# A change to a kernel

A Trainium2 kernel in raw Bass. Each change is traced through the code before it is run; then its result is given, and at the end why.

## The inputs

From the reference program:

~~~python
kernel_name = 'mk_seq_preln_d1_jaxref_r4_40e712'
~~~

The reference program's inputs, by name, type and shape:

~~~text
L0_attn_x: float32 [8, 512, 256]
L0_attn_ln1_w: float32 [256]
L0_attn_ln1_b: float32 [256]
L0_attn_q_w: float32 [64, 256]
L0_attn_q_b: float32 [64]
L0_attn_k_w: float32 [64, 256]
L0_attn_k_b: float32 [64]
L0_attn_v_w: float32 [256, 256]
L0_attn_v_b: float32 [256]
L0_attn_o_w: float32 [256, 256]
L0_attn_o_b: float32 [256]
L0_attn_ln2_w: float32 [256]
L0_attn_ln2_b: float32 [256]
L0_attn_f1_w: float32 [1024, 256]
L0_attn_f1_b: float32 [1024]
L0_attn_f2_w: float32 [256, 1024]
L0_attn_f2_b: float32 [256]
L0_ffn_W_fc: float32 [1024, 256]
L0_ffn_ln_w: float32 [1024]
L0_ffn_ln_b: float32 [1024]
L0_ffn_W_proj: float32 [256, 1024]
~~~

## The kernel

This version passes the check below. Parts that the changes do not touch are left out, as marked.

~~~python
from contextlib import ExitStack
import concourse.bass as bass
from concourse import mybir
F32 = mybir.dt.float32
F32R = mybir.dt.float32r
ALU = mybir.AluOpType
ACT = mybir.ActivationFunctionType
AXX = mybir.AxisListType.X
P = 128
LN_EPS = 1e-5
ATTN_EPS = 1e-6
ABSMEAN_EPS = 1e-6
def later(g, n):
    return not isinstance(g, int) or g >= n
def build(nc, x, ln1_w, ln1_b, q_w, q_b, k_w, k_b, v_w, v_b, o_w, o_b, ln2_w, ln2_b, f1_w, f1_b,
          f2_w, f2_b, fc_w, ln3_w, ln3_b, pj_w, out):
    G, N, D = x.shape
    FQ = q_w.shape[0]
    H = f1_w.shape[0]
    T = N // P
# ... lines 21 to 28 left out
    with ExitStack() as ctx:
        def sb(name, shape, dt=F32):
            return ctx.enter_context(nc.sbuf_tensor(name, shape, dt))
# ... lines 32 to 63 left out
        xa = sb("xa", [P, T, D])
# ... lines 65 to 82 left out
        hr = [sb("h_hi", [P, 3, N], F32R), sb("h_lo", [P, 3, N], F32R)]
        h3 = sb("h3", [P, KH, N])
        sums = sb("sums", [P, 5, N])
        sq, hsum, sqsum = sums[:, 0:2], sums[:, 2], sums[:, 3]
        gr = [sb("g_hi", [P, 2, N], F32R), sb("g_lo", [P, 2, N], F32R)]
        bn = [sb(f"bn{n}", [P, T, 6]) for n in range(3)]
        mv = [sb(f"mv{n}", [P, T, 2]) for n in range(3)]
# ... lines 90 to 95 stand in the diff
        qk_raw = hring[:, 0, 0:D]
        wv_raw = hring[:, 1, :].rearrange("p (k d) -> p k d", k=KD)
        wo_raw = hring[:, 2, :].rearrange("p (k d) -> p k d", k=KD)
        woT = v32
        vec_rows, late_rows = z[0:5, 0, 0:P], z[0:26, 1, 0:P]
# ... lines 101 to 110 left out
        names = """x_loaded rows_loaded late_rows_loaded ln1b_loaded ln2b_loaded ob_loaded qk_raw_loaded
            v_raw_loaded f1_raw_loaded f2_raw_loaded fc_raw_loaded pj_raw_loaded consts_memset consts_ready
            vec_t vec_ready late_vec_t late_vec_ready dots_done bias_done vb_wide_ready qkT_done
            wqk_hi_ready wqk_ready woT_done woT_ready wvo_done wvo_hi_ready wvo_ready bvo_done bvo_ready
            f1T_done wf1_hi_ready f2T_done wf2_hi_ready abs_summed abs_tot_done theta_ready fc_low fc_tern
            pj_low pj_tern fcT_done wfc_ready pjT_done wpj_ready ln3_hi_ready ln3_lo_ready f1_scaled
            f1_summed wf1_staged wf2_staged w_lo_ready cpj_done rows_ready select_ready rows_spread
            cpj_ready v_ones_ready ln1_bn ln1_mv ln1_ve ln1_rs u_ready tu_done u_hi u_lo qk_done qk_minmax
# ... lines 119 to 125 stand in the diff
        s = {n: sem(n) for n in names}
        block = ctx.enter_context(nc.Block())
        def steps(engine, first, step, last):
            first()
            step(1)
# ... lines 131 to 135 left out
        def groups(i):
            g = [i + 1, i, i - 1, i - 2]
            if not isinstance(i, int):
                return g
            return [n if 0 <= n < G else None for n in g]
        def is_step(i, n):
            return isinstance(i, int) and i == n
# ... lines 143 to 146 left out
        def following(i):
            return i + 2 if not isinstance(i, int) or i + 2 < G else None
        @block.sync
        def _(sp):
            def load_rows(rows, column, done):
                for src, c in rows:
                    n = src.shape[0] // P
                    sp.dma_start(column[c:c + n, :], src.rearrange("(r p) -> r p", p=P)).then_inc(s[done], 16)
            def load_wide(dst, src, done):
                sp.dma_start(dst, src.rearrange("(r d) -> r d", r=1).to_broadcast([P, D])).then_inc(s[done], 16)
# ... lines 157 to 173 left out
            def load_x(g):
                offset = sp.snap(g * (N * D)) if not isinstance(g, int) else g * N * D
                if not isinstance(g, int):
                    n1_count, xpb_count = sp.snap(4 * g), sp.snap(g + 0)
                sp.wait_ge(s["n1_ready"], 4 * g if isinstance(g, int) else n1_count)
                sp.wait_ge(s["xpb_ready"], g if isinstance(g, int) else xpb_count)
                sp.dma_start(x_sb[:], group_rows(x_flat, offset)).then_inc(s["x_loaded"], 16)
            def store(g):
                offset = sp.snap(g * (N * D)) if not isinstance(g, int) else g * N * D
# ... lines 183 to 202 left out
        def _(pe):
# ... lines 204 to 207 left out
            def flip(src, banks, k):
                for t in range(T):
                    mm = pe.transpose(banks[:, t * P:(t + 1) * P], src[:, t, k * P:(k + 1) * P], ident[:])
# ... lines 211 to 241 left out
            def prep_f1(n):
                k, half = n // 2, n % 2
                b = bank[("f0", "f1")[half]]
                if n == 0:
                    pe.wait_ge(s["f1_raw_loaded"], 16)
                    pe.wait_ge(s["late_vec_ready"], 1)
                if n >= 2:
                    pe.wait_ge(s["wf1_staged"], n - 1)
                for m in range(4):
                    mm = pe.transpose(b[:, m * P:(m + 1) * P], f1_raw[:, 4 * half + m, k * P:(k + 1) * P], ident[:])
                mm.then_inc(s["f1T_done"], 1)
            def prep_f2(n):
                b = bank[("y0", "y1")[n % 2]]
                if n == 0:
                    pe.wait_ge(s["f2_raw_loaded"], 16)
                    pe.wait_ge(s["woT_ready"], 1)
                if n == 1:
                    pe.wait_ge(s["wvo_ready"], 1)
                if n >= 2:
                    pe.wait_ge(s["wf2_staged"], n - 1)
                for q in range(4):
                    k, e = 2 * n + q // 2, q % 2
                    mm = pe.transpose(b[:, q * P:(q + 1) * P], f2_raw[:, e, k * P:(k + 1) * P], ident[:])
                mm.then_inc(s["f2T_done"], 1)
            def prep_theta():
                pe.wait_ge(s["abs_summed"], 8)
                pe.wait_ge(s["z2_lo"], 2)
                pe.matmul(bank["p1"][:, 0:8], mean_w[:], abs_sum[:], start=True, stop=True).then_inc(s["abs_tot_done"], 1)
            def prep_fc(n):
                k, half = n // 2, n % 2
                b = bank[("p0", "p1")[half]]
                if n == 0:
                    pe.wait_ge(s["fc_tern"], 1)
                    pe.wait_ge(s["xa_ready"], 4)
# ... lines 276 to 294 left out
            def prep_cpj(k):
                if k == 0:
# ... lines 297 to 299 left out
                    pe.wait_ge(s["xa_ready"], 4)
# ... lines 301 to 309 left out
            def tu(g, k, pj):
# ... lines 311 to 313 left out
                if k == 0 and later(g, 1):
                    pe.wait_ge(s["z2_lo"], 2 * (g - 1) + 1)
# ... lines 316 to 320 left out
            def qk_proj(g):
                if g is None:
                    return
                pe.wait_ge(s["u_lo"], 2 * g + 2)
# ... lines 325 to 331 left out
            def v_proj(g, half, fc):
# ... lines 333 to 336 left out
                if fc is not None:
                    pe.wait_ge(s["z3_lo"], 2 * fc + half + 1)
# ... lines 339 to 363 left out
            def attend(g, t, pj):
# ... lines 365 to 381 left out
                elif t == 0:
                    pe.wait_ge(s["xa_ready"], 4 * (g - 1) + 4)
                elif t == 1:
                    pe.wait_ge(s["z2_lo"], 2 * (g - 1) + 2)
                elif t == 3:
                    pe.wait_ge(s["xa_ready"], 4 * g + 1)
# ... lines 388 to 392 left out
            def tz2(g, k):
                if g is None:
                    return
                pe.wait_ge(s["z2_ready"], 4 * g + 4)
                pe.wait_ge(s["xa_ready"], 4 * g + (3 if k == 0 else 2))
                flip(z, bank[("x", "p1")[k]], k).then_inc(s["tz2_done"], 1)
            def f1(g, m):
                if g is None:
                    return
                if m == 0:
                    pe.wait_ge(s["z2_lo"], 2 * g + 2)
                    pe.wait_ge(s["z2_hi"], 2 * g + 2)
# ... lines 405 to 407 left out
                if later(g, 1) or m >= 2:
                    pe.wait_ge(s["h_gelu"], 8 * g + m - 1)
# ... lines 410 to 413 left out
            def f2(g, k):
                if g is None:
                    return
                if k == 0:
                    if later(g, 1):
                        pe.wait_ge(s["y_ready"], 2 * (g - 1) + 2)
# ... lines 420 to 422 left out
                pe.wait_ge(s["h_lo_odd" if k % 2 else "h_lo_even"], 4 * g + k // 2 + 1)
                pe.wait_ge(s["h_hi_ready"], 8 * g + k + 1)
# ... lines 425 to 428 left out
                mm.then_inc(s["f2_step"], 1)
            def tz3(g, k, at, pj):
                if g is None:
                    return
                pe.wait_ge(s["z3_ready"], 4 * g + 4)
                if at is not None and k == 0:
                    pe.wait_ge(s["qk_minmax"], 2 * at + 2)
                elif at is not None:
                    pe.wait_ge(s["u_lo"], 2 * at + 2)
                elif k == 0 and later(g, G - 1):
                    pe.wait_ge(s["z3_lo"], 2 * (g - 1) + 1)
                elif k == 0:
                    pe.wait_ge(s["z2_lo"], 2 * (g + 1) + 1)
                else:
                    pe.wait_ge(s["h3_gelu"], 8 * pj + 8)
                flip(z, bank[("x", "c")[k]], k).then_inc(s["tz3_done"], 1)
            def fc_up(g, m, at, pj):
                if g is None:
                    return
                if m == 0:
                    pe.wait_ge(s["z3_lo"], 2 * g + 2)
                    pe.wait_ge(s["z3_hi"], 2 * g + 2)
# ... lines 451 to 454 left out
                if is_step(g, G - 1):
                    if m in (1, 2):
                        pe.wait_ge(s["h_gelu"], 8 * g + m + 6)
# ... lines 458 to 469 left out
            def proj(g, k, ml):
                if g is None:
                    return
                if k == 0:
                    if isinstance(g, int) and g == 0:
                        pe.wait_ge(s["wpj_ready"], 4)
                    if ml is not None:
                        pe.wait_ge(s["xa_ready"], 4 * ml + 4)
                        pe.wait_ge(s["z2_lo"], 2 * ml + 2)
# ... lines 479 to 489 left out
            def moment(g, n, fc):
                if g is None:
                    return
                if n == 0:
# ... lines 494 to 496 left out
                    elif is_step(g, G - 2):
                        pe.wait_ge(s["hsum_step"], 7 * g + 7)
                        pe.wait_ge(s["z3_lo"], 2 * fc + 1)
                    else:
                        pe.wait_ge(s["hsum_step"], 7 * g + 7)
                        pe.wait_ge(s["h3_gelu"], 8 * fc + 1)
                if n == T:
                    pe.wait_ge(s["sqsum_step"], 7 * g + 7)
                src, t, column = (hsum, n, T + n) if n < T else (sqsum, n - T, n - T)
# ... lines 506 to 519 left out
            def step(i):
                at, ml, fc, pj = groups(i)
                tu(at, 0, pj); tu(at, 1, pj); f1(ml, 0); proj(pj, 0, ml); f1(ml, 1); qk_proj(at); f1(ml, 2)
                f1(ml, 3); proj(pj, 1, ml); f2(ml, 0); tz3(fc, 0, at, pj); tz3(fc, 1, at, pj); f2(ml, 1)
                proj(pj, 2, ml); v_proj(at, 0, fc); proj(pj, 3, ml); f1(ml, 4); v_proj(at, 1, fc); f1(ml, 5)
                scores(at, 0); f1(ml, 6); f2(ml, 2); fc_up(fc, 0, at, pj); proj(pj, 4, ml); moment(pj, 0, fc)
                proj(pj, 5, ml); moment(pj, 1, fc); moment(pj, 2, fc); scores(at, 1); moment(pj, 3, fc)
                moment(pj, 4, fc); moment(pj, 5, fc); proj(pj, 6, ml); moment(pj, 6, fc); proj(pj, 7, ml)
                moment(pj, 7, fc); f2(ml, 3); f1(ml, 7); fc_up(fc, 1, at, pj); f2(ml, 4); fc_up(fc, 2, at, pj)
                attend(at, 0, pj); attend(at, 1, pj); fc_up(fc, 3, at, pj); attend(at, 2, pj)
                fc_up(fc, 4, at, pj); attend(at, 3, pj); fc_up(fc, 5, at, pj); f2(ml, 5); fc_up(fc, 6, at, pj)
                f2(ml, 6); fc_up(fc, 7, at, pj); tz2(at, 0); tz2(at, 1); f2(ml, 7)
# ... lines 532 to 557 left out
        def _(act):
# ... lines 559 to 561 left out
            def prep_wqk():
                act.wait_ge(s["qkT_done"], 1)
                act.wait_ge(s["vec_ready"], 1)
                for k in range(KD):
                    act.activation(wqk[0][:, k, :], bank["p1"][:, k * P:(k + 1) * P], ACT.Copy,
                                   scale=ln1w_c[:, k:k + 1]).then_inc(s["wqk_hi_ready"], 1)
            def prep_wvo():
                act.wait_ge(s["wvo_done"], 1)
                act.wait_ge(s["vec_ready"], 1)
                for k in range(KD):
                    act.activation(wvo[0][:, k, :], bank["y1"][:, k * D:(k + 1) * D], ACT.Copy,
                                   scale=ln1w_c[:, k:k + 1]).then_inc(s["wvo_hi_ready"], 1)
# ... lines 574 to 576 left out
            def stage(b, n, scale, staged):
# ... lines 578 to 582 left out
                act.activation(hring[:, n % 3, :], b[:], ACT.Copy, scale=scale).then_inc(s[staged], 1)
            def prep_f1(n):
                k, half = n // 2, n % 2
                act.wait_ge(s["f1T_done"], n + 1)
                if n == 0:
                    act.wait_ge(s["late_vec_ready"], 1)
                act.activation(wf1[0][:, k, half * 512:(half + 1) * 512], bank[("f0", "f1")[half]][:], ACT.Copy,
                               scale=ln2w_c[:, k:k + 1]).then_inc(s["wf1_hi_ready"], 1)
                stage(bank[("f0", "f1")[half]], n, ln2w_c[:, k:k + 1], "wf1_staged")
            def prep_f2(n):
                act.wait_ge(s["f2T_done"], n + 1)
                act.activation(wf2[0][:, 2 * n:2 * n + 2, :].rearrange("p k d -> p (k d)"),
                               bank[("y0", "y1")[n % 2]][:], ACT.Copy).then_inc(s["wf2_hi_ready"], 1)
                stage(bank[("y0", "y1")[n % 2]], 4 + n, 1.0, "wf2_staged")
            def prep_f1_bias():
                act.wait_ge(s["f1_scaled"], 1)
                for m in range(KH):
                    act.activation(f1_raw[:, m, :], f1_raw[:, m, :], ACT.Copy,
                                   accum_out=dots[:, m:m + 1]).then_inc(s["f1_summed"], 1)
            def prep_abs(n):
                if n == 0:
                    act.wait_ge(s["fc_raw_loaded"], 16)
                if n == 4:
                    act.wait_ge(s["pj_raw_loaded"], 16)
                if n:
                    act.wait_ge(s["abs_summed"], n)
                act.activation(abs_out[:], h3[:, n, :], ACT.Abs,
                               accum_out=abs_sum[:, n:n + 1]).then_inc(s["abs_summed"], 1)
# ... lines 611 to 642 left out
            def qk_h(g):
                if g is None:
                    return
                act.wait_ge(s["qk_ready"], g + 1)
                if later(g, 1):
                    act.wait_ge(s["s_done"], 3 * (g - 1) + 3)
                act.activation(q_stack[0:FQ, :], qk[0:FQ, :], ACT.Copy).then_inc(s["qk_hi_ready"], 1)
                act.activation(k_stack[FQ:P, :], qk[FQ:P, :], ACT.Copy).then_inc(s["qk_hi_ready"], 1)
                act.activation(k_stack[0:FQ, :], qk[FQ:P, :], ACT.Copy).then_inc(s["qk_hi_ready"], 1)
# ... lines 652 to 658 left out
            def a_off(g, j):
                if g is None:
                    return
                if j == 0 and later(g, 1):
                    act.wait_ge(s["av_done"], 4 * (g - 1) + 4)
                w = N - (j + 1) * P
                act.wait_ge(s["a_hi_diag"], 4 * g + (j + 1 if j < 2 else 4))
# ... lines 666 to 671 stand in the diff
                if k == 0 and later(g, 1):
                    act.wait_ge(s["f1_done"], 8 * (g - 1) + 8)
                act.wait_ge(s["tz2_done"], 2 * g + k + 1)
                act.activation(z2T[0][:, k, :], bank[("x", "p1")[k]][:], ACT.Copy).then_inc(s["z2_hi"], 1)
            def gelu(g, m):
                if g is None:
                    return
                act.wait_ge(s["f1_done"], 8 * g + m + 1)
                if m >= 3:
                    act.wait_ge(s["h_lo_odd" if (m - 3) % 2 else "h_lo_even"], 4 * g + (m - 3) // 2 + 1)
                elif later(g, 1):
                    act.wait_ge(s["h_lo_odd"], 4 * g)
                    act.wait_ge(s["h_lo_even"], 4 * g)
                if m == 0 and isinstance(g, int) and g == 0:
                    act.wait_ge(s["bias_done"], 3)
                if m < 3 and isinstance(g, int) and g == 0:
                    act.wait_ge(s["w_lo_ready"], 8)
                act.activation(hring[:, m % 3, :], bank[("f0", "f1")[m % 2]][:], ACT.Gelu,
                               bias=f1_bias[:, m:m + 1]).then_inc(s["h_gelu"], 1)
            def h_hi(g, m):
                if g is None:
                    return
                act.wait_ge(s["h_gelu"], 8 * g + m + 1)
                if later(g, 1) or m >= 3:
                    act.wait_ge(s["f2_step"], 8 * g + (m - 2 if m >= 3 else 0))
                act.activation(hr[0][:, m % 3, :], hring[:, m % 3, :], ACT.Copy).then_inc(s["h_hi_ready"], 1)
            def z3_hi(g, k):
                if g is None:
                    return
                if k == 0 and later(g, 1):
                    act.wait_ge(s["fc_done"], 8 * (g - 1) + 8)
                act.wait_ge(s["tz3_done"], 2 * g + k + 1)
                act.activation(z3T[0][:, k, :], bank[("x", "c")[k]][:], ACT.Copy).then_inc(s["z3_hi"], 1)
            def gelu3(g, m):
                if g is None:
                    return
                act.wait_ge(s["fc_done"], 8 * g + m + 1)
                if later(g, 1):
                    act.wait_ge(s["g_lo_ready"], 8 * (g - 1) + m + 1)
                    act.wait_ge(s["g_hi_ready"], 8 * (g - 1) + m + 1)
                    act.wait_ge(s["sq_ready"], 8 * (g - 1) + m + 1)
                    act.wait_ge(s["hsum_step"], 7 * (g - 1) + max(m, 1))
                act.activation(h3[:, m, :], fc_bank(g, m)[:], ACT.Gelu).then_inc(s["h3_gelu"], 1)
            def g_hi(g, m):
                if g is None:
                    return
                act.wait_ge(s["h3_gelu"], 8 * g + m + 1)
                if later(g, 1) or m >= 2:
                    act.wait_ge(s["pj_step"], 8 * g + (m - 1 if m >= 2 else 0))
                act.activation(gr[0][:, m % 2, :], h3[:, m, :], ACT.Copy,
                               scale=ln3w_c[:, m:m + 1]).then_inc(s["g_hi_ready"], 1)
            def square(g, m):
                if g is None:
                    return
                act.wait_ge(s["h3_gelu"], 8 * g + m + 1)
                if later(g, 1) or m >= 2:
                    act.wait_ge(s["sqsum_step"], 7 * g + (max(m - 2, 1) if m >= 2 else 0))
                act.activation(sq[:, m % 2, :], h3[:, m, :], ACT.Square).then_inc(s["sq_ready"], 1)
            def first():
# ... lines 731 to 756 stand in the diff
                gelu3(G - 2, 1); h_hi(G - 1, 5); square(G - 2, 1); gelu3(G - 2, 2); gelu(G - 1, 6)
# ... lines 758 to 764 stand in the diff
                square(G - 1, 3); square(G - 1, 4); gelu3(G - 1, 6); g_hi(G - 1, 2); square(G - 1, 5)
                g_hi(G - 1, 3); gelu3(G - 1, 7); square(G - 1, 6); g_hi(G - 1, 4); square(G - 1, 7)
                g_hi(G - 1, 5); g_hi(G - 1, 6); g_hi(G - 1, 7)
            steps(act, first, step, last)
        @block.vector
        def _(dve):
# ... lines 771 to 782 left out
            def prep_dots():
                dve.wait_ge(s["vec_ready"], 1)
                dve.wait_ge(s["ln1b_loaded"], 16)
                for n, (src, col) in enumerate(((qk_raw, 10), (wv_raw[:, 0, :], 8), (wv_raw[:, 1, :], 9))):
# ... lines 787 to 789 left out
                    dve.tensor_tensor_reduce(dot_out, src, ln1b_b, 1.0, 0.0, ALU.mult, ALU.add,
# ... lines 791 to 795 left out
                for k in range(KD):
                    dve.tensor_scalar(vb_wide[:, k, :], mean_w[:], 0.0, vb_full[:, k:k + 1],
                                      ALU.mult, ALU.add).then_inc(s["vb_wide_ready"], 1)
            def prep_wqk():
                dve.wait_ge(s["wqk_hi_ready"], 2)
                for k in range(KD):
                    mm = dve.scalar_tensor_tensor(wqk[1][:, k, :], bank["p1"][:, k * P:(k + 1) * P],
                                                  ln1w_c[:, k:k + 1], wqk[0][:, k, :].bitcast(F32),
                                                  ALU.mult, ALU.subtract)
                mm.then_inc(s["wqk_ready"], 1)
            def prep_wvo():
                dve.wait_ge(s["wvo_hi_ready"], 2)
                for k in range(KD):
                    mm = dve.scalar_tensor_tensor(wvo[1][:, k, :], bank["y1"][:, k * D:(k + 1) * D],
                                                  ln1w_c[:, k:k + 1], wvo[0][:, k, :].bitcast(F32),
                                                  ALU.mult, ALU.subtract)
                mm.then_inc(s["wvo_ready"], 1)
            def prep_f1_bias():
                dve.wait_ge(s["f1_summed"], KH)
                dve.wait_ge(s["late_vec_ready"], 1)
                dve.tensor_tensor(f1_bias[:], dots[:, 0:KH], f1b_c, ALU.add).then_inc(s["bias_done"], 1)
            def prep_theta():
# ... lines 818 to 821 left out
                dve.tensor_scalar(theta[:, 0:2], abs_tot[:], 0.5 * H / (H * D), 0.5 * ABSMEAN_EPS,
                                  ALU.mult, ALU.add).then_inc(s["theta_ready"], 1)
                dve.wait_ge(s["theta_ready"], 2)
                dve.tensor_scalar(theta[:, 2:4], theta[:, 0:2], -1.0, None, ALU.mult).then_inc(s["theta_ready"], 1)
# ... lines 826 to 837 left out
            def prep_select():
# ... lines 839 to 842 left out
                for r in range(2):
                    dve.tensor_scalar(row_select[:, r, :], mean_w[0:4, :], float(H), dots[0:4, 8 + r:9 + r],
                                      ALU.mult, ALU.mult).then_inc(s["select_ready"], 1)
            def prep_ln3():
                dve.wait_ge(s["ln3_hi_ready"], 2)
                for c, src in enumerate((ln3w_c, ln3b_c)):
                    dve.tensor_tensor(ln3_split[:, :, 2 + c], src, ln3_split[:, :, c].bitcast(F32),
                                      ALU.subtract).then_inc(s["ln3_lo_ready"], 1)
            def stats(n, src, t, ready):
                dve.bn_stats(bn[n][:, t, :], src[:, t, :]).then_inc(s[f"ln{n + 1}_bn"], 1)
            def aggregate(n, g):
# ... lines 854 to 856 left out
                dve.tensor_scalar(fence[:], mean_w[:, 0:1], 1.0, None, ALU.mult)
                for t in range(T):
                    dve.bn_aggr(mv[n][:, t, :], bn[n][:, t, :]).then_inc(s[f"ln{n + 1}_mv"], 1)
                dve.wait_ge(s[f"ln{n + 1}_mv"], 4 * g + 4)
                dve.tensor_scalar(ve[n][:, 0, :], mv[n][:, :, 1], 1.0, LN_EPS, ALU.mult, ALU.add).then_inc(s[f"ln{n + 1}_ve"], 1)
                if n == 0:
                    dve.tensor_scalar(ve[n][:, 1, :], mv[n][:, :, 1], 1.0 + LN_EPS, LN_EPS * LN_EPS,
                                      ALU.mult, ALU.add).then_inc(s["ln1_ve"], 1)
            def normalise(dst, src, n, t, row, ready):
                dve.tensor_scalar(dst[:, t, :], src[:, t, :], mv[n][:, t, 0:1], rs[n][:, row, t:t + 1],
                                  ALU.subtract, ALU.mult).then_inc(s[ready], 1)
# ... lines 868 to 876 left out
            def ln1_u(g):
                if g is None:
                    return
                dve.wait_ge(s["ln1_rs"], g + 1)
                if later(g, 1):
                    dve.wait_ge(s["tu_done"], 2 * (g - 1) + 2)
                for t in range(T):
                    normalise(u, x_sb, 0, t, 1, "u_ready")
            def n1(g):
                if g is None:
# ... lines 887 to 892 stand in the diff
            def lo_part(dst, b, hi, ready):
                dve.tensor_tensor(dst, b, hi.bitcast(F32), ALU.subtract).then_inc(s[ready], 1)
            def u_lo(g, k):
                if g is None:
                    return
                dve.wait_ge(s["u_hi"], 2 * g + k + 1)
                lo_part(uT[1][:, k, :], bank[("x", "c")[k]][:], uT[0][:, k, :], "u_lo")
            def qk_mm(g, pj):
                if g is None:
                    return
                dve.wait_ge(s["qk_done"], g + 1)
                if pj is not None and later(pj, 1):
                    dve.wait_ge(s["out_stored"], 16 * pj)
                if later(g, 1):
                    dve.wait_ge(s["qk_lo_ready"], 2 * (g - 1) + 2)
                    dve.wait_ge(s["qk_hi_ready"], 3 * (g - 1) + 3)
                dve.tensor_scalar(qk_exp, bank["x"][:], qk_bias[:], 0.0, ALU.add, ALU.min).then_inc(s["qk_minmax"], 1)
                dve.tensor_scalar(qk, bank["x"][:], qk_bias[:], 0.0, ALU.add, ALU.max).then_inc(s["qk_minmax"], 1)
# ... lines 911 to 918 left out
            def v_sum(g, half):
# ... lines 920 to 922 left out
                if half == 0 and isinstance(g, int) and g == 0:
# ... lines 924 to 931 left out
            def a_split(g, half):
# ... lines 933 to 935 left out
                for j, b, c0, n in tiles:
# ... lines 937 to 939 left out
                    dve.tensor_tensor(a[0][:, j, 0:P], bank[b][:, c0:c0 + P], mask[:],
                                      ALU.mult).then_inc(s["a_hi_diag"], 1)
# ... lines 942 to 947 left out
            def attn_out(g, t):
# ... lines 949 to 958 left out
                dve.scalar_tensor_tensor(xa[:, t, :], bank[b][:, 0:D], rden[:, t:t + 1], xa[:, t, :],
                                         ALU.mult, ALU.add).then_inc(s["xa_ready"], 1)
            def ln2_part(g, t):
                if g is None:
                    return
                dve.wait_ge(s["xa_ready"], 4 * g + t + 1)
                stats(1, xa, t, None)
            def ln2_end(g):
                if g is None:
                    return
# ... lines 969 to 984 stand in the diff
                dve.wait_ge(s["z2_hi"], 2 * g + k + 1)
                lo_part(z2T[1][:, k, :], bank[("x", "p1")[k]][:], z2T[0][:, k, :], "z2_lo")
            def h_lo(g, m):
                if g is None:
                    return
                dve.wait_ge(s["h_hi_ready"], 8 * g + m + 1)
                if later(g, 1) or m >= 3:
                    dve.wait_ge(s["f2_step"], 8 * g + (m - 2 if m >= 3 else 0))
                dve.tensor_tensor(hr[1][:, m % 3, :], hring[:, m % 3, :], hr[0][:, m % 3, :].bitcast(F32),
                                  ALU.subtract).then_inc(s["h_lo_odd"], 1)
            def y_sum(g, h):
                if g is None:
                    return
                if h == 0:
                    dve.wait_ge(s["f2_step"], 8 * g + 8)
# ... lines 1000 to 1005 stand in the diff
                if g is None:
                    return
                dve.wait_ge(s["y_ready"], 2 * g + h + 1)
                for t in (2 * h, 2 * h + 1):
                    stats(2, y, t, None)
            def ln3_end(g):
                if g is None:
                    return
# ... lines 1014 to 1028 stand in the diff
                dve.wait_ge(s["z3_hi"], 2 * g + k + 1)
                lo_part(z3T[1][:, k, :], bank[("x", "c")[k]][:], z3T[0][:, k, :], "z3_lo")
            def g_lo(g, m):
                if g is None:
                    return
                dve.wait_ge(s["g_hi_ready"], 8 * g + m + 1)
                if later(g, 1) or m >= 2:
                    dve.wait_ge(s["pj_step"], 8 * g + (m - 1 if m >= 2 else 0))
                dve.wait_ge(s["h3_gelu"], 8 * g + m + 1)
                dve.scalar_tensor_tensor(gr[1][:, m % 2, :], h3[:, m, :], ln3w_c[:, m:m + 1],
                                         gr[0][:, m % 2, :].bitcast(F32), ALU.mult, ALU.subtract).then_inc(s["g_lo_ready"], 1)
# ... lines 1040 to 1047 left out
            def var_eps(g):
# ... lines 1049 to 1054 left out
                dve.tensor_scalar(neg_mu[:], b[:, T:2 * T], -1.0, None, ALU.mult).then_inc(s["moments"], 1)
                dve.wait_ge(s["moments"], 3 * g + 1)
                dve.tensor_tensor(mu_sq[:], neg_mu[:], neg_mu[:], ALU.mult).then_inc(s["moments"], 1)
# ... lines 1058 to 1061 left out
            def correct(g):
# ... lines 1063 to 1065 left out
                dve.tensor_tensor(neg_mu_rs[:], neg_mu[:], rs[3][:, 0, :], ALU.mult).then_inc(s["scale_ready"], 1)
                dve.wait_ge(s["scale_ready"], g + 1)
                dve.wait_ge(s["yc_ready"], g + 1)
                for t in range(T):
                    dve.scalar_tensor_tensor(yc[:, t, :], csum_b, neg_mu_rs[:, t:t + 1], yc[:, t, :],
                                             ALU.mult, ALU.add).then_inc(s["corrected"], 1)
            def output(g, at):
# ... lines 1073 to 1078 left out
                elif later(g, 1):
                    dve.wait_ge(s["out_stored"], 16 * g)
                for t in range(T):
                    dve.scalar_tensor_tensor(out_sb[:, t, :], bank[("p0", "p1")[t // 2]][:, (t % 2) * D:(t % 2 + 1) * D],
                                             rs[3][:, 0, t:t + 1], yc[:, t, :], ALU.mult, ALU.add).then_inc(s["out_ready"], 1)
            def first():
                consts(); ln1_stats(0); prep_vec(); ln1_u(0); prep_dots(); prep_late_vec(); n1(0); u_lo(0, 0)
# ... lines 1086 to 1116 stand in the diff
                g_lo(G - 1, 4); g_lo(G - 1, 5); var_eps(G - 1); g_lo(G - 1, 6); g_lo(G - 1, 7); correct(G - 1)
                output(G - 1, None)
            steps(dve, first, step, last)
        @block.gpsimd
        def _(pool):
# ... lines 1122 to 1138 left out
            def prep_f1_bias():
                pool.wait_ge(s["f1T_done"], 4)
                pool.wait_ge(s["ln2b_loaded"], 16)
                pool.tensor_tensor(f1_raw, f1_raw, ln2b_b.unsqueeze(1).to_broadcast([P, KH, D]),
                                   ALU.mult).then_inc(s["f1_scaled"], 1)
            def rstd(n, g, two):
# ... lines 1145 to 1148 left out
                if later(g, 1):
                    pool.wait_ge(s[("u_ready", "z2_ready", "z3_ready")[n]], 4 * (g - 1) + 4)
# ... lines 1151 to 1153 left out
                pool.tensor_tensor(rs[n][:, 0:c, :].rearrange("p c t -> p (c t)"),
                                   ve[n][:, 0:c, :].rearrange("p c t -> p (c t)"),
                                   neg_half[:, 0:c * T], ALU.pow).then_inc(rs_s, 1)
            def n1o(g):
# ... lines 1158 to 1160 left out
                if isinstance(g, int) and g == 0:
                    pool.wait_ge(s["ob_loaded"], 32)
                pool.tensor_tensor(xa[:], xa[:], ob_b[:].unsqueeze(1).to_broadcast([P, T, D]),
                                   ALU.add).then_inc(s["n1o_ready"], 1)
            def xpb_(g):
                if g is None:
                    return
                if isinstance(g, int) and g == 0:
# ... lines 1169 to 1174 left out
            def xs_(g):
                if g is None:
                    return
                pool.wait_ge(s["xa_ready"], 4 * g + 4)
                pool.wait_ge(s["xpb_ready"], g + 1)
                if later(g, 1):
                    pool.wait_ge(s["y_ready"], 2 * (g - 1) + 2)
# ... lines 1182 to 1184 left out
                pool.tensor_tensor(xs[:], xpb[:], xa[:], ALU.add).then_inc(s["xs_ready"], 1)
# ... lines 1186 to 1200 left out
            def a_mask(g):
# ... lines 1202 to 1204 left out
                pool.tensor_tensor(a[1][:, :, 0:P], a[1][:, :, 0:P].bitcast(F32), mask[:].unsqueeze(1).to_broadcast([P, T, P]),
                                   ALU.mult).then_inc(s["a_lo_masked"], 1)
            def h_lo(g, m):
                if g is None:
                    return
                pool.wait_ge(s["h_hi_ready"], 8 * g + m + 1)
                if later(g, 1) or m >= 3:
                    pool.wait_ge(s["f2_step"], 8 * g + (m - 2 if m >= 3 else 0))
                pool.tensor_tensor(hr[1][:, m % 3, :], hring[:, m % 3, :], hr[0][:, m % 3, :].bitcast(F32),
                                   ALU.subtract).then_inc(s["h_lo_even"], 1)
# ... lines 1215 to 1236 left out
            def rstd3(g):
# ... lines 1238 to 1242 left out
                pool.tensor_tensor(rs[3][:, 0, :], ve[3][:, 0, :], neg_half[:, 0:T], ALU.pow).then_inc(s["rs3_ready"], 1)
            def yc_(g):
                if g is None:
                    return
                pool.wait_ge(s["y_ready"], 2 * g + 2)
# ... lines 1248 to 1251 left out
            def first():
                consts(); rstd(0, 0, True); xpb_(0); qk_sum(0); prep_w(0); v_lo(0, 0); n1o(0); prep_w(1)
                v_lo(0, 1); a_mask(0); prep_f1_bias(); prep_w(2); prep_w(3); prep_w(4); rstd(1, 0, False)
                rstd(0, 1, True); prep_w(5); prep_w(6); prep_w(7); xs_(0); xpb_(1); qk_sum(1); h_lo(0, 0)
                n1o(1); v_lo(1, 0); h_lo(0, 2); v_lo(1, 1); a_mask(1); h_lo(0, 4); rstd(0, 2, True); h_lo(0, 6)
                rstd(1, 1, False)
            def step(i):
                at, ml, fc, pj = groups(i)
                nx = following(i)
                sqsum_step(pj, 1); sqsum_step(pj, 2); h_lo(ml, 0); rstd(2, fc, False); xs_(ml)
                sqsum_step(pj, 3); qk_sum(at); xpb_(at); sqsum_step(pj, 4); v_lo(at, 0); h_lo(ml, 2)
# ... lines 1263 to 1296 left out
~~~

## The check

Each version is built for the chip and then run in the instruction-level simulator with its race detector on. The run must end, and the outputs must be finite and agree with the reference within bounds. A version can fail by a data race, a semaphore race, a deadlock, NaN or inf, wrong values, a read of memory that it has not written, or a refusal by the build. The simulator fills memory that was never written with NaN and refuses most reads of bytes that still belong to an earlier tile. The race detector takes semaphore waits and drains, with what follows from them, as order. Queue order serves between TensorE's matmuls and transposes, except in the row-tile case below; on another engine it does not order a compute instruction's write after an earlier compute instruction's read, whatever the distance. It also counts as data races, when nothing orders them, two engines on one PSUM bank and 32-partition quadrant, reads included; two matmuls from different row tiles of one tiling mode into one bank and quadrant; and two Pool instructions in which different Q7 cores both read or both write the same 16 partitions, the cores being counted from each operand's start partition. A wait on an engine's compute instruction covers its earlier compute instructions. Most reads of SBUF or PSUM bytes last written under another tensor's name are refused, padding included.

## Change 1, to the kernel above

~~~diff
--- before.py
+++ after.py
@@ -90,6 +90,7 @@
         ve = [sb(f"ve{n}", [P, 2, T]) for n in range(4)]
         rs = [sb(f"rs{n}", [P, 2, T]) for n in range(4)]
         fence = sb("fence", [P, 1])
+        shift = [None, sb("shift2", [P, T]), sb("shift3", [P, T])]
         den = sb("den", [P, T])
         rden = sb("rden", [P, T])
         neg_mu, mu_sq, var_raw, neg_mu_rs = [sb(n, [P, T]) for n in ("neg_mu", "mu_sq", "var_raw", "neg_mu_rs")]
@@ -119,7 +120,7 @@
             qk_exp_ready qk_ready qk_hi_ready qk_lo_ready v_done v_ready v_hi_ready v_lo_ready s_done
             a_hi_diag a_hi_off a_lo_ready a_lo_masked av_done den_ready rden_ready n1_ready n1o_ready
             xa_ready ln2_bn ln2_mv ln2_ve ln2_rs z2_ready tz2_done z2_hi z2_lo xpb_ready xs_ready f1_done
-            h_gelu h_hi_ready h_lo_even h_lo_odd f2_step y_ready ln3_bn ln3_mv ln3_ve ln3_rs z3_ready
+            h_gelu h_hi_ready h_lo_even h_lo_odd f2_step y_ready ln3_bn ln3_mv ln3_ve ln3_rs z3_ready shift2_ready shift3_ready
             tz3_done z3_hi z3_lo fc_done h3_gelu hsum_step hsum_last sq_ready sqsum_step g_hi_ready
             g_lo_ready pj_step var_done moments var_ready scale_ready corrected rs3_ready yc_ready out_ready
             out_stored""".split()
@@ -666,6 +667,29 @@
                 act.wait_ge(s["s_done"], 3 * g + j + 1)
                 act.activation(a[0][:, j, P:P + w], bank[("x", "c", "x")[j]][:, P:P + w],
                                ACT.Copy).then_inc(s["a_hi_off"], 1)
+            def normalise(src, n, ready):
+                for t in range(T):
+                    act.activation(z[:, t, :], src[:, t, :], ACT.Identity, bias=shift[n][:, t:t + 1],
+                                   scale=rs[n][:, 0, t:t + 1]).then_inc(s[ready], 1)
+            def z2(g, fc):
+                if g is None:
+                    return
+                act.wait_ge(s["shift2_ready"], g + 1)
+                act.wait_ge(s["xa_ready"], 4 * g + 4)
+                if fc is not None:
+                    act.wait_ge(s["tz3_done"], 2 * fc + 2)
+                elif later(g, 1):
+                    act.wait_ge(s["tz2_done"], 2 * (g - 1) + 2)
+                normalise(xa, 1, "z2_ready")
+            def z3(g):
+                if g is None:
+                    return
+                act.wait_ge(s["shift3_ready"], g + 1)
+                act.wait_ge(s["y_ready"], 2 * g + 2)
+                act.wait_ge(s["tz2_done"], 2 * min(g + 1, G - 1) + 2 if isinstance(g, int) else 2 * (g + 1) + 2)
+                if isinstance(g, int) and g == G - 1:
+                    act.wait_ge(s["tz3_done"], 2 * (g - 1) + 2)
+                normalise(y, 2, "z3_ready")
             def z2_hi(g, k):
                 if g is None:
                     return
@@ -731,26 +755,26 @@
                 prep_wqk(); prep_wo(); u_hi(0, 0); u_hi(0, 1); prep_wvo(); qk_e(0); prep_f1(0); prep_bvo()
                 qk_h(0); v_h(0, 0); prep_abs(0); prep_f1(1); prep_abs(1); a_off(0, 0); a_off(0, 1); v_h(0, 1)
                 a_off(0, 2); prep_abs(2); prep_f1(2); prep_abs(3); prep_abs(4); prep_abs(5); prep_abs(6)
-                prep_f1(3); prep_f2(0); prep_f1_bias(); prep_abs(7); prep_f2(1); prep_f2(2); z2_hi(0, 0)
+                prep_f1(3); prep_f2(0); prep_f1_bias(); prep_abs(7); prep_f2(1); prep_f2(2); z2(0, None); z2_hi(0, 0)
                 z2_hi(0, 1); u_hi(1, 0); u_hi(1, 1); prep_f2(3); gelu(0, 0); gelu(0, 1); h_hi(0, 0); qk_e(1)
                 prep_fc(0); gelu(0, 2); h_hi(0, 1); prep_fc(1); qk_h(1); prep_ln3(); v_h(1, 0); prep_fc(2)
                 prep_fc(3); gelu(0, 3); prep_pj(0); prep_pj(1); prep_pj(2); a_off(1, 0); a_off(1, 1); prep_pj(3)
                 h_hi(0, 2); gelu(0, 4); h_hi(0, 3); prep_rows(); v_h(1, 1); a_off(1, 2); prep_cpj(); gelu(0, 5)
-                h_hi(0, 4); h_hi(0, 5); gelu(0, 6); h_hi(0, 6); gelu(0, 7); h_hi(0, 7); z2_hi(1, 0); z2_hi(1, 1)
+                h_hi(0, 4); h_hi(0, 5); gelu(0, 6); h_hi(0, 6); gelu(0, 7); h_hi(0, 7); z2(1, None); z2_hi(1, 0); z2_hi(1, 1)
             def step(i):
                 at, ml, fc, pj = groups(i)
                 g_hi(pj, 0); square(pj, 0); g_hi(pj, 1); square(pj, 1); u_hi(at, 0); u_hi(at, 1); gelu(ml, 0)
                 square(pj, 2); square(pj, 3); h_hi(ml, 0); g_hi(pj, 2); gelu(ml, 1); h_hi(ml, 1); qk_e(at)
-                gelu(ml, 2); g_hi(pj, 3); z3_hi(fc, 0); z3_hi(fc, 1); qk_h(at); g_hi(pj, 4); square(pj, 4)
+                gelu(ml, 2); g_hi(pj, 3); z3(fc); z3_hi(fc, 0); z3_hi(fc, 1); qk_h(at); g_hi(pj, 4); square(pj, 4)
                 square(pj, 5); gelu(ml, 3); h_hi(ml, 2); v_h(at, 0); gelu(ml, 4); square(pj, 6); g_hi(pj, 5)
                 h_hi(ml, 3); h_hi(ml, 4); a_off(at, 0); v_h(at, 1); a_off(at, 1); gelu3(fc, 0); square(pj, 7)
                 g_hi(pj, 6); gelu(ml, 5); g_hi(pj, 7); gelu(ml, 6); a_off(at, 2); h_hi(ml, 5); h_hi(ml, 6)
                 gelu3(fc, 1); gelu(ml, 7); gelu3(fc, 2); gelu3(fc, 3); gelu3(fc, 4); h_hi(ml, 7); gelu3(fc, 5)
-                gelu3(fc, 6); gelu3(fc, 7); z2_hi(at, 0); z2_hi(at, 1)
+                gelu3(fc, 6); gelu3(fc, 7); z2(at, fc); z2_hi(at, 0); z2_hi(at, 1)
             def last():
                 square(G - 3, 0); g_hi(G - 3, 0); square(G - 3, 1); gelu(G - 1, 0); h_hi(G - 1, 0)
                 square(G - 3, 2); gelu(G - 1, 1); g_hi(G - 3, 1); square(G - 3, 3); gelu(G - 1, 2)
-                square(G - 3, 4); g_hi(G - 3, 2); z3_hi(G - 2, 0); z3_hi(G - 2, 1); h_hi(G - 1, 1)
+                square(G - 3, 4); g_hi(G - 3, 2); z3(G - 2); z3_hi(G - 2, 0); z3_hi(G - 2, 1); h_hi(G - 1, 1)
                 gelu(G - 1, 3); h_hi(G - 1, 2); g_hi(G - 3, 3); gelu(G - 1, 4); gelu3(G - 2, 0)
                 square(G - 3, 5); square(G - 3, 6); g_hi(G - 3, 4); square(G - 3, 7); g_hi(G - 3, 5)
                 h_hi(G - 1, 3); g_hi(G - 3, 6); square(G - 2, 0); gelu(G - 1, 5); g_hi(G - 3, 7); h_hi(G - 1, 4)
@@ -758,7 +782,7 @@
                 square(G - 2, 2); h_hi(G - 1, 6); gelu3(G - 2, 3); g_hi(G - 2, 0); g_hi(G - 2, 1)
                 gelu(G - 1, 7); h_hi(G - 1, 7); square(G - 2, 3); gelu3(G - 2, 4); square(G - 2, 4)
                 gelu3(G - 2, 5); g_hi(G - 2, 2); gelu3(G - 2, 6); square(G - 2, 5); g_hi(G - 2, 3)
-                square(G - 2, 6); g_hi(G - 2, 4); gelu3(G - 2, 7); g_hi(G - 2, 5); z3_hi(G - 1, 0)
+                square(G - 2, 6); g_hi(G - 2, 4); gelu3(G - 2, 7); g_hi(G - 2, 5); z3(G - 1); z3_hi(G - 1, 0)
                 z3_hi(G - 1, 1); square(G - 2, 7); g_hi(G - 2, 6); g_hi(G - 2, 7); gelu3(G - 1, 0)
                 gelu3(G - 1, 1); square(G - 1, 0); square(G - 1, 1); gelu3(G - 1, 2); g_hi(G - 1, 0)
                 square(G - 1, 2); gelu3(G - 1, 3); gelu3(G - 1, 4); g_hi(G - 1, 1); gelu3(G - 1, 5)
@@ -887,6 +911,7 @@
                     return
                 if later(g, 1):
                     dve.wait_ge(s["xs_ready"], (g - 1) + 1)
+                    dve.wait_ge(s["z2_ready"], 4 * (g - 1) + 4)
                 dve.wait_ge(s["ln1_rs"], g + 1)
                 for t in range(T):
                     normalise(xa, x_sb, 0, t, 0, "n1_ready")
@@ -969,16 +994,16 @@
                 if later(g, 1):
                     dve.wait_ge(s["z2_ready"], 4 * (g - 1) + 4)
                 aggregate(1, g)
-            def z2(g, fc):
+            def shift_of(n, g):
+                dve.scalar_tensor_tensor(shift[n][:], mv[n][:, :, 0], -1.0, rs[n][:, 0, :], ALU.mult,
+                                         ALU.mult).then_inc(s[f"shift{n + 1}_ready"], 1)
+            def shift2(g):
                 if g is None:
                     return
                 dve.wait_ge(s["ln2_rs"], g + 1)
-                if fc is not None:
-                    dve.wait_ge(s["tz3_done"], 2 * fc + 2)
-                elif later(g, 1):
-                    dve.wait_ge(s["tz2_done"], 2 * (g - 1) + 2)
-                for t in range(T):
-                    normalise(z, xa, 1, t, 0, "z2_ready")
+                if later(g, 1):
+                    dve.wait_ge(s["z2_ready"], 4 * (g - 1) + 4)
+                shift_of(1, g)
             def z2_lo(g, k):
                 if g is None:
                     return
@@ -1000,6 +1025,7 @@
                     dve.wait_ge(s["xs_ready"], g + 1)
                     if later(g, 1):
                         dve.wait_ge(s["yc_ready"], (g - 1) + 1)
+                        dve.wait_ge(s["z3_ready"], 4 * (g - 1) + 4)
                 dve.tensor_tensor(y[:, 2 * h:2 * h + 2, :].rearrange("p t d -> p (t d)"), bank[("y0", "y1")[h]][:],
                                   xs[:, 2 * h:2 * h + 2, :].rearrange("p t d -> p (t d)"), ALU.add).then_inc(s["y_ready"], 1)
             def ln3_part(g, h):
@@ -1014,15 +1040,13 @@
                 if later(g, 1):
                     dve.wait_ge(s["z3_ready"], 4 * (g - 1) + 4)
                 aggregate(2, g)
-            def z3(g):
+            def shift3(g):
                 if g is None:
                     return
                 dve.wait_ge(s["ln3_rs"], g + 1)
-                dve.wait_ge(s["tz2_done"], 2 * min(g + 1, G - 1) + 2 if isinstance(g, int) else 2 * (g + 1) + 2)
-                if isinstance(g, int) and g == G - 1:
-                    dve.wait_ge(s["tz3_done"], 2 * (g - 1) + 2)
-                for t in range(T):
-                    normalise(z, y, 2, t, 0, "z3_ready")
+                if later(g, 1):
+                    dve.wait_ge(s["z3_ready"], 4 * (g - 1) + 4)
+                shift_of(2, g)
             def z3_lo(g, k):
                 if g is None:
                     return
@@ -1086,31 +1110,31 @@
                 u_lo(0, 1); prep_wqk(); prep_wvo(); qk_mm(0, None); v_sum(0, 0); qk_l(0); v_sum(0, 1)
                 a_split(0, 0); a_split(0, 1); ln1_stats(1); attn_out(0, 0); attn_out(0, 1); ln2_part(0, 0)
                 attn_out(0, 2); attn_out(0, 3); ln2_part(0, 1); ln2_part(0, 2); ln2_part(0, 3); ln2_end(0)
-                z2(0, None); ln1_u(1); z2_lo(0, 0); z2_lo(0, 1); prep_f1_bias(); u_lo(1, 0); u_lo(1, 1)
+                shift2(0); ln1_u(1); z2_lo(0, 0); z2_lo(0, 1); prep_f1_bias(); u_lo(1, 0); u_lo(1, 1)
                 prep_theta(); prep_tern(0); qk_mm(1, None); n1(1); prep_tern(1); v_sum(1, 0); qk_l(1)
                 prep_select(); prep_ln3(); v_sum(1, 1); h_lo(0, 1); a_split(1, 0); ln1_stats(2); h_lo(0, 3)
                 a_split(1, 1); h_lo(0, 5); attn_out(1, 0); attn_out(1, 1); ln2_part(1, 0); attn_out(1, 2)
                 ln2_part(1, 1); attn_out(1, 3); ln2_part(1, 2); ln2_part(1, 3); ln2_end(1); ln1_u(2)
-                z2(1, None); h_lo(0, 7); z2_lo(1, 0); z2_lo(1, 1)
+                shift2(1); h_lo(0, 7); z2_lo(1, 0); z2_lo(1, 1)
             def step(i):
                 at, ml, fc, pj = groups(i)
                 nx = following(i)
                 y_sum(fc, 0); g_lo(pj, 0); g_lo(pj, 1); u_lo(at, 0); u_lo(at, 1); y_sum(fc, 1); ln3_part(fc, 0)
-                ln3_part(fc, 1); ln3_end(fc); qk_mm(at, pj); g_lo(pj, 2); z3(fc); h_lo(ml, 1); z3_lo(fc, 0)
+                ln3_part(fc, 1); ln3_end(fc); qk_mm(at, pj); g_lo(pj, 2); shift3(fc); h_lo(ml, 1); z3_lo(fc, 0)
                 g_lo(pj, 3); z3_lo(fc, 1); v_sum(at, 0); n1(at); g_lo(pj, 4); qk_l(at); v_sum(at, 1)
                 a_split(at, 0); g_lo(pj, 5); h_lo(ml, 3); ln1_stats(nx); g_lo(pj, 6); g_lo(pj, 7)
                 a_split(at, 1); var_eps(pj); correct(pj); output(pj, at); h_lo(ml, 5); attn_out(at, 0)
                 ln2_part(at, 0); ln1_u(nx); attn_out(at, 1); ln2_part(at, 1); attn_out(at, 2); attn_out(at, 3)
-                ln2_part(at, 2); ln2_part(at, 3); ln2_end(at); h_lo(ml, 7); z2(at, fc); z2_lo(at, 0)
+                ln2_part(at, 2); ln2_part(at, 3); ln2_end(at); h_lo(ml, 7); shift2(at); z2_lo(at, 0)
                 z2_lo(at, 1)
             def last():
                 y_sum(G - 2, 0); ln3_part(G - 2, 0); g_lo(G - 3, 0); y_sum(G - 2, 1); ln3_part(G - 2, 1)
-                ln3_end(G - 2); g_lo(G - 3, 1); z3(G - 2); g_lo(G - 3, 2); z3_lo(G - 2, 0); z3_lo(G - 2, 1)
+                ln3_end(G - 2); g_lo(G - 3, 1); shift3(G - 2); g_lo(G - 3, 2); z3_lo(G - 2, 0); z3_lo(G - 2, 1)
                 h_lo(G - 1, 1); g_lo(G - 3, 3); g_lo(G - 3, 4); g_lo(G - 3, 5); h_lo(G - 1, 3); g_lo(G - 3, 6)
                 var_eps(G - 3); g_lo(G - 3, 7); correct(G - 3); h_lo(G - 1, 5); output(G - 3, None)
                 g_lo(G - 2, 0); h_lo(G - 1, 7); g_lo(G - 2, 1); y_sum(G - 1, 0); y_sum(G - 1, 1)
                 ln3_part(G - 1, 0); ln3_part(G - 1, 1); ln3_end(G - 1); g_lo(G - 2, 2); g_lo(G - 2, 3)
-                z3(G - 1); g_lo(G - 2, 4); g_lo(G - 2, 5); z3_lo(G - 1, 0); z3_lo(G - 1, 1); g_lo(G - 2, 6)
+                shift3(G - 1); g_lo(G - 2, 4); g_lo(G - 2, 5); z3_lo(G - 1, 0); z3_lo(G - 1, 1); g_lo(G - 2, 6)
                 g_lo(G - 2, 7); var_eps(G - 2); hsum_last(G - 1, 1); hsum_last(G - 1, 2); correct(G - 2)
                 g_lo(G - 1, 0); output(G - 2, None); g_lo(G - 1, 1); hsum_last(G - 1, 3); hsum_last(G - 1, 4)
                 g_lo(G - 1, 2); hsum_last(G - 1, 5); g_lo(G - 1, 3); hsum_last(G - 1, 6); hsum_last(G - 1, 7)
~~~

### Trace

1. The diff in order.
   - `shift`: two new `[P, T]` SBUF tensors, with `None` at index 0.
   - Names: `shift2_ready`, `shift3_ready`.
   - ScalarE gains `normalise`, `z2`, `z3`. They read `xa`, `y`, `rs[1]`, `rs[2]` and `shift`, write `z`, and increment `z2_ready`/`z3_ready`.
   - ScalarE `first`/`step`/`last`: each new call stands directly before its `z2_hi` or `z3_hi` pair.
   - VectorE `n1`: new wait on `z2_ready`.
   - VectorE `z2` becomes `shift_of` plus `shift2`.
   - VectorE `y_sum`: new wait on `z3_ready`.
   - VectorE `z3` becomes `shift3`.
   - VectorE call lists: `shift2`/`shift3` take the exact places of `z2`/`z3`.

2. Arithmetic and legality. The old form is `(src - mean) * rstd`. The new one is `Identity(rs * src + shift)` with `shift = (mean * -1.0) * rs`, which is the same value up to fp32 rounding. The Trainium skill gives ACTIVATE as `func(scale * in + bias)`, with `[128,1]` pointers allowed for both. `shift[n][:, t:t + 1]` and `rs[n][:, 0, t:t + 1]` are such pointers in SBUF. `mv[n][:, :, 0]`, `rs[n][:, 0, :]` and `shift[n][:]` all have shape `[P, T]`. `n` is only 1 or 2, so `None` is never indexed. `f"shift{n + 1}_ready"` gives `shift2_ready` and `shift3_ready`, both listed. Growth is 16 bytes of data per partition for each tensor (T = 4 by the counts of 4 per group).

3. Is each new operand written before ScalarE reads it? For g=0, `shift2` waits `ln2_rs` >= 1, so `rs[1]` is ready. `mv[1]` was closed by the wait on `ln2_mv` >= 4 inside `aggregate`. ScalarE then waits `shift2_ready` >= 1 and `xa_ready` >= 4. It has no direct wait on `ln2_rs`, but the shift increment follows from it. For `z3(0)`, `shift3_ready` >= 1 carries `ln3_rs`, and `y_ready` >= 2 covers both halves of `y`. All these reads are ordered.

4. Can `shift`, `rs` or `mv` be overwritten under ScalarE? `shift2(1)` waits `z2_ready` >= 4, so all four activations of group 0 are over. `shift3(g)` waits `z3_ready` >= 4(g-1)+4. Pool's `rstd` waits the same counts before writing `rs[1]` or `rs[2]`. That also covers VectorE's read of `rs` in `shift_of`, since the activations follow the shift. `mv` is rewritten in `aggregate`, behind the printed `z2_ready`/`z3_ready` waits. Closed for the first, middle and last groups.

5. `xa` is the risky one: its reader moved off VectorE, and VectorE writes it next. `n1(1)` now waits `z2_ready` >= 4 besides `xs_ready`. A middle `n1(g)` waits 4(g-1)+4. Pool's `n1o` also writes `xa` in place. It adds the output bias to what `n1` wrote, but not all its waits are printed. `attn_out(g)` comes after `n1(g)` on the same queue, so it inherits that wait. For `n1o`, the function lines 1158 to 1160 are not printed; its purpose needs `n1_ready` of the same group, whose first increment already follows `z2_ready`.

6. `y`: `y_sum(g, 0)` now waits `z3_ready` >= 4(g-1)+4. Half 1 comes later on the VectorE queue, after the same wait. The last, `y_sum(G-1, 0)`, needs 4(G-2)+4, which `z3(G-2)` supplies. Closed.

7. `z` write after transpose read. `z2(at, fc)` waits `tz3_done` >= 2fc+2. With i=1 that is `z2(2, 0)` waiting for 2. `z2(1, None)` waits `tz2_done` >= 2. `z3(0)` waits `tz2_done` >= 4, that is, group 1's transposes. `z3(G-1)` waits `tz2_done` >= 2G and `tz3_done` >= 2(G-2)+2. These are the removed waits carried over. Before `z2(0)`, `z` holds `vec_rows` and `late_rows`. VectorE's `prep_vec` and `prep_late_vec` come before `shift2(0)`, and ScalarE waits `late_vec_ready` in `prep_f1(0)`. The transposed rows are therefore behind `z2(0)`.

8. Who relied on `z2_ready` as a VectorE increment? `tz2` writes banks `x` and `p1`, and `tz3` writes `x` and `c`. The new increment waits on `shift2_ready` or `shift3_ready`, issued from the old VectorE slots, so the earlier VectorE bank reads remain covered. The `z2_lo` and `z3_lo` writes follow `z2_hi`/`z3_hi`, which wait `f1_done` and `fc_done`. The removed `tz2_done`/`tz3_done` waits on VectorE leave no printed write unguarded.

9. Semaphore meanings: `z2_ready` and `z3_ready` each have one incrementing engine, four per group, and the old definitions are gone. No wait can be met by two sources.

10. Deadlock in a step, i=1 (at=2, ml=1, fc=0, pj=None), then with pj present. TensorE reaches `tz3(fc, 0)` after `f1(ml, 3)`, `proj(pj, 1)` and `f2(ml, 0)`. ScalarE reaches `z3(fc)` after `gelu(ml, 2)`, `qk_e(at)` and `g_hi(pj, 3)`. The last waits `pj_step` >= 8pj+2, which `proj(pj, 1)` should give, before `tz3`. `qk_e` needs `qk_mm(at, pj)`, before `shift3` on VectorE. Pool's `rstd(2, fc)` needs `h_lo(ml, 0)`, so `h_hi(ml, 0)`, which precedes `z3` on ScalarE. No cycle.

11. End of a step: `z2(at, fc)` stands behind `gelu3(fc, 7)`, which needs `fc_up(fc, 7)`. TensorE issues that before `tz2(at, 0)`. `h_hi(ml, 7)` needs `f2_step` 8ml+5, from `f2(ml, 4)`, also earlier. VectorE's `ln2_end(at)` waits only for the previous group's z2. No cycle; the next step's `n1` finds `z2(ml)` already issued.

12. Does the prologue close? `z2(0, None)` is behind ScalarE `prep_f2(2)`, which waits `f2T_done` >= 3. If TensorE issued `tz2(0, 0)` before its `prep_f2(2)`, it would wait for `z2_ready` while ScalarE waited for `f2T_done`. The TensorE prologue is in left-out lines 506 to 519. Printed waits allow the safe order: TensorE `prep_f2(2)` needs `wf2_staged` >= 1, from `prep_f2(0)`. Pool puts `prep_w(3)` and `prep_w(4)` before `rstd(1, 0)`. Nothing printed forms a cycle.

13. Tail: `z3(G-1)` is behind `g_hi(G-2, 5)`, which waits `pj_step` 8(G-2)+4. A tail with `tz3(G-1, 0)` before `proj(G-2, 3)` would hang, but TensorE's `last` is left out too. `shift3(G-1)` follows `g_lo(G-2, 3)`, which needs only the second projection step. `z2(1, None)` behind `h_hi(0, 7)` needs `f2(0, 4)`, the same kind of dependence.

14. Weighing: data hazards are closed in both directions. The riskiest new access is ScalarE's read of `xa` against the next `n1`, closed by `dve.wait_ge(s["z2_ready"], 4 * (g - 1) + 4)`. The remaining doubt is a queue-order hang in the unseen TensorE prologue or tail. The printed lines show none, so a pass is forecast.

Verdict before the run: it passes the check (chance of passing: 80 in 100).

### Result

The version passed the check. It also gave the right result on a Trainium2 chip.

## Why change 1 passed

A near version deadlocked:

~~~text
DeadlockException: Deadlock detected!
simulate(): machine quiescent with 9 timeline(s) still parked — deadlock:
  The program has branches, so an instruction said to be still to come may never run.
  Core 0: PE is stuck at I-2754 (EventSemaphore, just before kernel.py:211): z3_ready (Sem209) is 28 and must be >= 32. Everything found on this core that adds to it has run; ACT I-4050 (Activation, kernel.py:672) is the last in program order.
  Core 0: ACT is stuck at I-4205 (Activation, kernel.py:728): tz3_done (Sem212) is 14 and must be >= 15. PE I-2758 (Matmult, kernel.py:211) would add 1, but comes 4 instructions after I-2754, where PE is stuck; 1 more instruction would add to it.
[cut]
~~~

From that version to this one:

~~~diff
--- before.py
+++ after.py
@@ -783,5 +783,5 @@
                 gelu(G - 1, 7); h_hi(G - 1, 7); square(G - 2, 3); gelu3(G - 2, 4); square(G - 2, 4)
                 gelu3(G - 2, 5); g_hi(G - 2, 2); gelu3(G - 2, 6); square(G - 2, 5); g_hi(G - 2, 3)
-                square(G - 2, 6); g_hi(G - 2, 4); gelu3(G - 2, 7); g_hi(G - 2, 5); z3_hi(G - 1, 0)
+                square(G - 2, 6); g_hi(G - 2, 4); gelu3(G - 2, 7); g_hi(G - 2, 5); z3(G - 1); z3_hi(G - 1, 0)
                 z3_hi(G - 1, 1); square(G - 2, 7); g_hi(G - 2, 6); g_hi(G - 2, 7); gelu3(G - 1, 0)
                 gelu3(G - 1, 1); square(G - 1, 0); square(G - 1, 1); gelu3(G - 1, 2); g_hi(G - 1, 0)
~~~

`z2` and `z3` moved from VectorE to ScalarE, so each group needs its ScalarE call ahead of its `z2_hi`/`z3_hi` pair. The near version lacks `z3(G - 1)` before `z3_hi(G - 1, 0)` in `last`.

The message shows the result. TensorE needs `z3_ready` 32 and finds 28: `4 * g + 4` gives g = 7, and seven groups of four increments had run. Everything found that adds to it had run. ScalarE is stuck needing `tz3_done` 15, which is `2 * g + k + 1` for g = 7, k = 0, and finds 14. TensorE would add that one only after its own wait. The message names both waits. The program-order rule comes from the code: with the call present, four activations raise `z3_ready` to 32 before ScalarE meets that wait.

The moved reads also need cross-engine order. `n1` overwrites `xa` and `y_sum` overwrites `y` on VectorE, while ScalarE now reads both. `dve.wait_ge(s["z2_ready"], 4 * (g - 1) + 4)` and the matching `z3_ready` wait state that order directly. `shift2` and `shift3` wait likewise before rewriting `shift`. The printed queues already imply it: on VectorE, `z2_lo` of the previous group comes before `n1`, and `z3_lo` of the previous group before `y_sum`, and each waits for a ScalarE `z2_hi` or `z3_hi` that follows the moved activations; `ln2_end` and `ln3_end` wait for `z2_ready` and `z3_ready` before `shift2` and `shift3`. A version without these waits was not run.

The trace in hindsight. The steps that decided it are 3 to 7 for the data and 10 to 13 for progress; step 1 had noted each new call before its `z2_hi` or `z3_hi` pair, the very thing the near version lacks.

Step 11, "waits only for the previous group's z2", is false: `aggregate` also waits `ln2_mv` >= 4g + 4. Step 13, "needs only the second projection step", is false: `g_lo(G - 2, 3)` also waits `g_hi_ready` and `h3_gelu`, both 8(G - 2) + 4. `g_hi(G - 2, 3)` stands before `z3(G - 1)` on ScalarE, so no cycle follows.

Step 5 inferred an `n1o` wait from left-out lines; steps 12 and 13 left the TensorE prologue and tail open. The pass settles those doubts for the simulator, and the chip gave the right result.

To carry over. When a producer moves to another engine in an unrolled or pipelined kernel, check that every group, the last included, has its call on the new queue before the waits that depend on it, and that each overwrite of its inputs on the old engine is ordered after it, by a wait of its own or by an earlier wait on that queue.
